# Gated cross-attention followed by a shared and routed mixture-of-experts layer

A Trainium2 kernel in raw Bass, and a series of changes to it. Each change is traced through the code, then its result is given.

The kernel works in three parts: it loads and splits constants and shared weights, loops over the batch for attention, shared experts and routing, and then loops over `NT` sorted tiles of `T` = 256 tokens for the routed experts. In the last loop the Sync queue loads `xt` and `raw`, the Tensor engine transposes into `x_bank`, the Vector queue scales into `xT`, and the pairs `xhi`/`xlo` and `whi`/`wlo` hold a rounded part and its remainder. Each of the M = 8 hidden chunks goes through an up chain, a Gelu, a second split and a down chain that trails by `LAG` = 4 chunks and accumulates in `y_bank`. Scalar scales the result by the gate into `yt`, and Pool adds it to the output with indirect DMAs. Many buffers alternate with the tile's parity, and counting semaphores such as `t_up`, `t_step`, `t_xraw`, `t_xhi` and `t_xlo` order the engines.

## The inputs

The reference program's inputs, by name, type and shape:

~~~text
x: float32 [8, 512, 256]
ctx_1024: float32 [8, 512, 256]
L0_xattn_igate_w: float32 [8, 768]
L0_xattn_igate_b: float32 [8]
L0_xattn_fgate_w: float32 [8, 768]
L0_xattn_fgate_b: float32 [8]
L0_xattn_ln_scale: float32 [256]
L0_ffn_g_shared: float32 [256]
L0_ffn_W1_s: float32 [2, 256, 1024]
L0_ffn_b1_s: float32 [2, 1024]
L0_ffn_W2_s: float32 [2, 1024, 256]
L0_ffn_b2_s: float32 [2, 256]
L0_ffn_g_routed: float32 [256]
L0_ffn_W1_r: float32 [8, 256, 1024]
L0_ffn_b1_r: float32 [8, 1024]
L0_ffn_W2_r: float32 [8, 1024, 256]
L0_ffn_b2_r: float32 [8, 256]
L0_ffn_centroids: float32 [256, 8]
~~~

## The kernel

This version passes the check below. Parts that the changes do not touch are left out, as marked.

~~~python
import concourse.bass as bass
from concourse import mybir
from contextlib import ExitStack
fp32 = mybir.dt.float32
fp32r = mybir.dt.float32r
bf16 = mybir.dt.bfloat16
i32 = mybir.dt.int32
ALU = mybir.AluOpType
ACT = mybir.ActivationFunctionType
AX = mybir.AxisListType
P = 128
LN_EPS = 1e-5
RMS_EPS = 1.1920928955078125e-07
NORM_EPS = 1e-6
MASKED = -1.0e30
def xattn_moe_kernel(nc, x, ctxt, ig_w, ig_b, fg_w, fg_b, ln_scale, g_s, W1_s, b1_s, W2_s, b2_s,
                     g_r, W1_r, b1_r, W2_r, b2_r, centroids, out):
    B, S, D = x.shape
    NH = ig_w.shape[0]
    DH = D // NH
    J = S // P
    KD = D // P
    HG = NH // KD
    NS, _, HID = W1_s.shape
    NE = W1_r.shape[0]
    M = HID // P
    VW = DH + 1
    HW = HG * VW
    PW = 3 * VW
    VPAD = 2
    C = B * J
    T = 256
    TJ = T // P
    TOPK = 2
    NT = (B * S * TOPK + NE * (T - 1)) // T
    NL = B * S // T
    SCALE = float(DH) ** -0.5
    IG, FG, TR = 0, 32, 64
    NR = 3
    HR = NR * NH
    KE = FG + HR
    CAP = B * S
    XW = D + 4
    RT = CAP // T
    xs_dram = nc.dram_tensor("sorted_tokens", [NE * CAP + T, XW], fp32).ap()
# ... lines 46 to 52 left out
    with whole:
        def sb(stack, name, shape, dt=fp32):
            return stack.enter_context(nc.sbuf_tensor(name, shape, dt))
        def sem(name):
            return whole.enter_context(nc.semaphore(name))
        psum = [whole.enter_context(nc.psum_tensor(f"bank{i}", [P, 512], fp32)) for i in range(8)]
# ... lines 59 to 63 left out
        A = lambda name, shape, dt=fp32: sb(stage_a, name, shape, dt)
# ... lines 65 to 78 left out
        WN = KD * HID
# ... lines 80 to 109 left out
        NPAIR = J * (J - 1) // 2
# ... lines 111 to 126 left out
        NHB = 3
        LAG = 2
# ... lines 129 to 132 left out
        JE = J * NE
# ... lines 134 to 158 left out
        LOADS = 3 + 4 * NR + 3 * NS
# ... lines 160 to 164 left out
        with nc.Block() as block:
            @block.sync
            def _(sp):
                sp.wait_ge(s_cpre, 1)
                loads = [
                    *[(gw_nat[IG + r * NH:IG + (r + 1) * NH, :], ig_w) for r in range(NR)],
                    *[(gw_nat[FG + r * NH:FG + (r + 1) * NH, :], fg_w) for r in range(NR)],
                    *[(ig_bias[r * NH:(r + 1) * NH, :], ig_b.rearrange("(h o) -> h o", o=1)) for r in range(NR)],
                    *[(fg_bias[FG + r * NH:FG + (r + 1) * NH, :], fg_b.rearrange("(h o) -> h o", o=1))
                      for r in range(NR)],
                    (lnsc[:, :], ln_scale.rearrange("(o d) -> o d", o=1).to_broadcast([P, D])),
                    (cent[:, :, :], centroids.rearrange("(k p) e -> p k e", p=P)),
                    *[(big[e][:, 0:WN].rearrange("p (k h) -> p k h", k=KD),
                       W1_s[e].rearrange("(k p) h -> p k h", p=P)) for e in range(NS)],
                    *[(big[e][:, WN:2 * WN].rearrange("p (m d) -> p m d", m=M),
                       W2_s[e].rearrange("(m p) d -> p m d", p=P)) for e in range(NS)],
                ]
                with nc.allow_non_contiguous_dma(reason="small transposed vectors"):
                    for n, (dst, src) in enumerate(loads):
                        sp.dma_start(dst, src).then_inc(s_load, 16)
                    sp.dma_start(gs_col[:, :], g_s.rearrange("(k p) -> p k", p=P)).then_inc(s_load, 16)
                    for e in range(NS):
                        sp.dma_start(b1s[:, e, :], b1_s[e, :].rearrange("(m p) -> p m", p=P)).then_inc(s_load, 16)
                assert len(loads) + 1 + NS == LOADS
                sp.wait_ge(s_load, 16 * (len(loads) + 1 + NS))
            @block.gpsimd
            def _(pool):
                nc.gpsimd.memset(ident[:, :], 0.0)
                nc.gpsimd.memset(negsel[:, :], 0.0)
# ... lines 194 to 221 left out
                nc.gpsimd.memset(eps[:, 1:2], RMS_EPS).then_inc(s_const, 1)
                pool.wait_ge(s_const, 1)
                nc.gpsimd.affine_select(out=ident[:, :], in_=ident[:, :], compare_op=ALU.not_equal, fill=1.0,
                                        base=0, pattern=[[-1, P]], channel_multiplier=1)
# ... lines 226 to 239 left out
                nc.gpsimd.memset(exp_lhs[0:HR, :], 1.0).then_inc(s_const, 1)
                pool.wait_ge(s_const, 2)
                for r in range(1, NR):
                    nc.gpsimd.affine_select(out=negsel[:, :], in_=negsel[:, :], compare_op=ALU.not_equal, fill=-1.0,
                                            base=-r * NH, pattern=[[-1, NH]], channel_multiplier=1)
                    nc.gpsimd.affine_select(out=pick_row[:, :], in_=pick_row[:, :], compare_op=ALU.not_equal, fill=1.0,
                                            base=-FG - r * NH, pattern=[[-1, NH]], channel_multiplier=1
                                            ).then_inc(s_const, 1)
                    pool.wait_ge(s_const, 2 + r)
                nc.gpsimd.affine_select(out=headmask[:, :], in_=headmask[:, :], compare_op=ALU.is_ge, fill=0.0,
                                        base=DH - 1, pattern=[[DH, HG]], channel_multiplier=-1)
                nc.gpsimd.affine_select(out=blockmask[:, :, :], in_=blockmask[:, :, :], compare_op=ALU.is_ge,
                                        fill=0.0, base=DH - 1, pattern=[[DH, HG], [0, VW]], channel_multiplier=-1)
                nc.gpsimd.tensor_copy(identb[:, :], ident[:, :])
                pool.wait_ge(s_wls, NS)
                nc.gpsimd.memset(spare[:, 0:J * NH * P], 0.0).then_inc(s_const, 1)
                pool.wait_ge(s_const, 5)
                for j in range(J):
                    last = nc.gpsimd.tensor_copy(exp_rhs[FG:KE, j, :, :],
# ... lines 259 to 261 left out
            def _(dve):
                nc.vector.memset(gw_nat, 0.0).then_inc(s_cpre, 1)
                nc.vector.memset(take_one[:, :], -1.0)
                nc.vector.memset(take_two[:, :], -1.0).then_inc(s_take, 1)
                dve.wait_ge(s_take, 1)
                for at in (IG, FG):
                    nc.vector.memset(take_one[at:at + NH, :], 0.0)
                    nc.vector.memset(take_two[at:at + 2 * NH, :], 0.0)
                dve.wait_ge(s_load, 16 * LOADS)
                dve.wait_ge(s_gwT, 1)
                pv = psum[0][:, 0:6 * KE].rearrange("p (n g) -> p n g", g=KE)
                nc.vector.tensor_copy(gate_w[:, :, :], pv[:, 0:2 * KD, :]).then_inc(s_cpre, 1)
                dve.wait_ge(s_cpre, 2)
                nc.vector.tensor_tensor(gate_w[:, KD:2 * KD, :], gate_w[:, KD:2 * KD, :], pv[:, 2 * KD:3 * KD, :],
                                        ALU.add).then_inc(s_cpre, 1)
                for e in range(NS):
                    dve.wait_ge(s_whs, e + 1)
                    nc.vector.tensor_tensor(wls[:, e, :], big[e][:, :], whs[:, e, :].bitcast(fp32), ALU.subtract
                                            ).then_inc(s_wls, 1)
            @block.scalar
            def _(sc):
                sc.wait_ge(s_load, 16 * LOADS)
                for e in range(NS):
                    nc.scalar.copy(whs[:, e, :], big[e][:, :]).then_inc(s_whs, 1)
            @block.tensor
            def _(pe):
                pe.wait_ge(s_load, 16 * LOADS)
                pe.wait_ge(s_const, 2)
                for n in range(3 * KD):
                    last = nc.tensor.transpose(psum[0][:, n * KE:(n + 1) * KE], gw_nat[:, n * P:(n + 1) * P],
                                               ident[0:KE, 0:KE])
                last.then_inc(s_gwT, 1)
# ... lines 294 to 316 left out
        OWN_FRONT, OWN_BACK, OWN_ROUTE = 25, 51, 21
        U = NS * M
        NW = (J - 1) * (J - 1) * NH
        ORDER = "S 0 H 0 U A 1 U F 1 U Q 2 U F 2 B U P 3 U 3 D U G T E U T U T U R V U V U V U R U W U X C U".split()
# ... lines 321 to 348 left out
        def passes(engine, parts):
            for _ in parts["front"](0):
                pass
            side_by_side(parts, -1, units=False)
            for b in range(B - 2):
                side_by_side(parts, b)
            side_by_side(parts, B - 2, front=False)
            side_by_side(parts, B - 1, back=False, front=False)
        class Steps:
            def __init__(self, engine, semaphore, i, n):
                self.engine, self.semaphore, self.first, self.n, self.k = engine, semaphore, i * n, n, 0
            def done(self, instruction):
                self.k += 1
                instruction.then_inc(self.semaphore, 1)
                self.engine.wait_ge(self.semaphore, self.first + self.k)
            def end(self):
                assert self.k == self.n, self.k
        with nc.Block() as block:
            @block.sync
            def _(sp):
                def load(dst, src, b, signal):
                    sp.dma_start(dst[:, :, :], src[b]).then_inc(signal, 16)
                load(xb, x_v, 0, s_x)
                load(cb, c_v, 0, s_c)
                load(xr, x_v, 0, s_xr)
                sp.dma_start(b2aug[0:NE, :], b2_r[:, :]).then_inc(s_b2, 16)
                sp.dma_start(b2aug[NE:NE + NS, :], b2_s[:, :]).then_inc(s_b2, 16)
                for b in range(1, B):
                    sp.wait_ge(q_ready, b)
                    load(xb, x_v, b, s_x)
                    sp.wait_ge(state_done, b)
                    load(cb, c_v, b, s_c)
                    sp.wait_ge(x1_ready, b)
                    load(xr, x_v, b, s_xr)
            @block.gpsimd
            def _(pool):
                def values(b):
                    pool.wait_ge(s_c, 16 * b + 16)
                    pool.wait_ge(qcT_ready, J * b + J)
                    nc.gpsimd.tensor_copy(vaug[:, :, 0:NH, 0:DH], cb[:, :, :].rearrange("p j (h e) -> p j h e", e=DH)
                                          ).then_inc(vaug_ready, 1)
                    for r in range(HG):
                        last = nc.gpsimd.tensor_scalar(qmask[:, 1, r, :], qcT[:, 1, :], headmask[:, r:r + 1], None,
                                                       ALU.mult)
                    last.then_inc(qmask_pool, 1)
                def weighted(b):
                    pool.wait_ge(eexp_ready, b + 1)
                    pool.wait_ge(vaug_ready, b + 1)
                    n = 0
                    for j in range(J - 1):
                        for i in range(j + 1):
                            w = eexp[:, (i * (J - 1) + j) * NH:(i * (J - 1) + j + 1) * NH]
                            last = nc.gpsimd.tensor_tensor(wv[:, n, :, :], vaug[:, i, 0:NH, :],
                                                           w.unsqueeze(2).to_broadcast([P, NH, VW]), ALU.mult)
                            n += 1
                    last.then_inc(wv_ready, 1)
                def scatter(b):
                    pool.wait_ge(slots_ready, b + 1)
                    if b == 0:
                        pool.wait_ge(s_fill, 16)
                    for j in range(J):
                        for k in range(TOPK):
                            nc.gpsimd.indirect_dma_start(
                                out=xs_pairs,
                                out_offset=bass.IndirectOffsetOnAxis(ap=slots[:, k, j:j + 1], axis=0),
                                in_=rowbuf[:, j, 2 * k:2 * k + D + 2], in_offset=None).then_inc(s_scat, 16)
                for b in range(2):
                    values(b)
                    weighted(b)
                for b in range(B):
                    scatter(b)
                    if b + 2 < B:
                        values(b + 2)
                        weighted(b + 2)
                pool.wait_ge(s_scat, 16 * TOPK * J * B)
            @block.scalar
            def _(sc):
                def front(b):
# ... lines 427 to 436 left out
                    own.done(nc.scalar.activation(f[:, 0, :], att_bank[3][FG:KE, :], ACT.Abs,
                                                  bias=fg_bias[FG:KE, :]))
                    own.done(nc.scalar.activation(f[:, 1, :], f[:, 0, :], ACT.Exp, scale=-1.0))
                    nc.scalar.activation(f[:, 0, :], f[:, 1, :], ACT.Ln, bias=1.0).then_inc(logsig_ready, 1)
                    own.end()
# ... lines 442 to 446 left out
                def back(b):
# ... lines 448 to 462 left out
                    for k in range(KD):
                        last = nc.scalar.copy(unT[:, k, :], att_bank[k][:, :])
                    last.then_inc(unT_ready, 1)
                    yield
                    yield
                def unit(b, k):
                    sc.wait_ge(up_done, U * b + k + 1)
                    if k >= NHB:
                        sc.wait_ge(unit_done, U * b + k - NHB + 1)
                    nc.scalar.activation(hraw[:, k % NHB, :], up_bank[k % 2][:, :], ACT.Gelu,
                                         bias=b1s[:, k // M, k % M:k % M + 1]).then_inc(gelu_done, 1)
                    sc.wait_ge(gelu_done, U * b + k + 1)
                    nc.scalar.copy(hhi[:, k % NHB, :], hraw[:, k % NHB, :]).then_inc(hhi_ready, 1)
                def finish(b):
                    sc.wait_ge(fin_ready, b + 1)
                    sc.dma_start(out_v[b], base[:, :, :]).then_inc(s_base_out, 16)
                def route(b):
                    sc.wait_ge(logit_read, b + 1)
                    nc.scalar.activation(prob[:, :, :], logits[:, :, :], ACT.Exp, scale=-1.0).then_inc(minus_exp, 1)
                    yield
                    yield
                    yield
                    sc.wait_ge(gT_done, b + 1)
                    nc.scalar.copy(gT[0:NE, :], att_bank[1][0:NE, :]).then_inc(gT_ready, 1)
                    yield
                    yield
# ... lines 489 to 491 left out
                def hand_over(b):
                    sc.wait_ge(xraw_ready, b + 1)
                    nc.scalar.copy(xhs[:, :, :], unT[:, :, :]).then_inc(xhs_ready, 1)
                passes(sc, {"front": front, "back": back, "unit": unit, "hand_over": hand_over,
                            "base": lambda b: None, "finish": finish, "route": route})
                sc.wait_ge(s_base_out, 16 * B)
            @block.vector
            def _(dve):
                ts, tt, stt = nc.vector.tensor_scalar, nc.vector.tensor_tensor, nc.vector.scalar_tensor_tensor
                def moments(own, src, bn6, mv):
                    for j in range(J):
                        last = nc.vector.bn_stats(bn6[:, j, :], src[:, j, :])
                    own.done(last)
                    for j in range(J):
                        last = nc.vector.bn_aggr(mv[:, j, :], bn6[:, j, :])
                    own.done(last)
                def rsqrt(own, v, e, nw):
                    own.done(ts(nw[:, 2, :], v, e, None, ALU.add))
                    own.done(ts(nw[:, 3, :].bitcast(i32), nw[:, 2, :].bitcast(i32), -0.5, float(0x5F3759DF),
                                ALU.mult, ALU.add))
                    for _ in range(3):
                        own.done(tt(nw[:, 0, :], nw[:, 3, :], nw[:, 3, :], ALU.mult))
                        own.done(stt(nw[:, 1, :], nw[:, 0, :], -0.5, nw[:, 2, :], ALU.mult, ALU.mult))
                        own.done(stt(nw[:, 3, :], nw[:, 1, :], 1.5, nw[:, 3, :], ALU.add, ALU.mult))
                def normed(dst, src, mv, nw):
                    for j in range(J):
                        last = ts(dst[:, j, :], src[:, j, :], mv[:, j, 0:1], nw[:, 3, j:j + 1],
                                  ALU.subtract, ALU.mult)
                    return last
                def front(b):
                    own = Steps(dve, chain_f, b, OWN_FRONT)
# ... lines 523 to 576 left out
                def back(b):
# ... lines 578 to 586 left out
                    for j in range(J):
# ... lines 588 to 600 left out
                        for g in range(KD):
                            pvv = att_bank[2 + g][:, 0:HG * PW].rearrange("p (h e) -> p h e", e=PW)[:, :, 0:VW]
                            dst = hn[:, j, g * HG:(g + 1) * HG, :]
                            if j > 0:
                                last = tt(dst, dst, pvv, ALU.add)
                            else:
                                last = nc.vector.tensor_copy(dst, pvv)
                        last.then_inc(hn_ready, 1)
# ... lines 609 to 650 left out
                def unit(b, k):
                    dve.wait_ge(hhi_ready, U * b + k + 1)
                    tt(hlo[:, k % NHB, :], hraw[:, k % NHB, :], hhi[:, k % NHB, :].bitcast(fp32), ALU.subtract
                       ).then_inc(hlo_ready, 1)
                def finish(b):
                    dve.wait_ge(unit_done, U * b + U)
                    dve.wait_ge(base_ready, b + 1)
                    for h in range(2):
                        last = tt(base[:, 2 * h:2 * h + 2, :], base[:, 2 * h:2 * h + 2, :],
                                  down_bank[h][:, :].rearrange("p (j d) -> p j d", d=D), ALU.add)
                    last.then_inc(fin_ready, 1)
                def hand_over(b):
                    dve.wait_ge(unT_ready, b + 1)
                    dve.wait_ge(logit_done, b + 1)
                    for k in range(KD):
                        last = ts(unT[:, k, :], unT[:, k, :], gs_col[:, k:k + 1], None, ALU.mult)
                    last.then_inc(xraw_ready, 1)
                    dve.wait_ge(xhs_ready, b + 1)
                    tt(xls[:, :, :], unT[:, :, :], xhs[:, :, :].bitcast(fp32), ALU.subtract).then_inc(xls_ready, 1)
                def to_add(b):
                    if b > 0:
                        dve.wait_ge(s_base_out, 16 * b)
                    else:
                        dve.wait_ge(s_fill, 16)
                    tt(base[:, :, :], x1[:, :, :], hh[:, :, :], ALU.add).then_inc(base_ready, 1)
# ... lines 676 to 735 left out
                def tables():
# ... lines 737 to 748 left out
                    own.done(nc.vector.tensor_tensor_scan(ends, zcol[:, :].to_broadcast([P, NE]), ntile, 0.0, ALU.add, ALU.add))
                    owner = spot[:, 256:256 + NT * NE].rearrange("p (n e) -> p n e", e=NE)
                    begun = spot[:, 640:640 + NT * NE].rearrange("p (n e) -> p n e", e=NE)
                    own_n, past, at = spot[:, 192:192 + NT], spot[:, 64:64 + NT], spot[:, 128:128 + NT]
                    own.done(tt(owner, numbers[:, :].unsqueeze(2).to_broadcast([P, NT, NE]),
                                ends.unsqueeze(1).to_broadcast([P, NT, NE]), ALU.is_ge))
                    nc.vector.tensor_reduce(own_n, owner, AX.X, ALU.add)
                    own.done(tt(begun, owner, ntile.unsqueeze(1).to_broadcast([P, NT, NE]), ALU.mult))
                    own.done(nc.vector.tensor_reduce(past, begun, AX.X, ALU.add))
                    own.done(stt(at, own_n, float(RT), numbers[:, :], ALU.mult, ALU.add))
# ... lines 759 to 761 left out
                    nc.vector.tensor_copy(tile_expert[:, :], own_n)
                    tt(owner, own_n.unsqueeze(2).to_broadcast([P, NT, NE]),
                       expert_no[:, :].unsqueeze(1).to_broadcast([P, NT, NE]), ALU.is_equal)
                    col, diag = spot[0:TJ * NE, 40:41], spot[0:TJ * NE, 48:48 + TJ * NE]
                    dve.wait_ge(absent_turned, 1)
# ... lines 767 to 777 left out
                    for h in range(TJ):
                        own.done(tt(begun, owner, least[:, h:h + 1, :].to_broadcast([P, NT, NE]), ALU.mult))
                        own.done(nc.vector.tensor_reduce(pad_token[:, :, h], begun, AX.X, ALU.add))
                    own.end()
# ... lines 782 to 784 left out
            def _(pe):
                mm, tr = nc.tensor.matmul, nc.tensor.transpose
                def front(b):
# ... lines 788 to 790 left out
                    pe.wait_ge(s_c, 16 * b + 16)
                    if not (isinstance(b, int) and b == 0):
                        pe.wait_ge(hn_ready, J * b)
                    if b > 1:
# ... lines 795 to 815 left out
                def back(b):
                    pe.wait_ge(wv_ready, b + 1)
                    if not (isinstance(b, int) and b == 0):
                        pe.wait_ge(logit_read, b)
                    for g in range(KD):
# ... lines 821 to 828 left out
                    for j in range(J):
                        cj = slice(j * P, (j + 1) * P)
                        if j > 0:
                            pe.wait_ge(hn_ready, J * b + j)
                        if j == 3 and b > 0:
                            pe.wait_ge(counts_read, b)
                        for g in range(KD):
# ... lines 836 to 876 left out
                def second(b, k):
                    pe.wait_ge(hlo_ready, U * b + k + 1)
                    e, m = k // M, k % M
                    wsl = slice(WN + m * D, WN + (m + 1) * D)
                    for j in range(J):
                        for t, (h, w) in enumerate(((hhi, whs), (hhi, wls), (hlo, whs))):
                            last = mm(down_bank[j // 2][:, (j % 2) * D:(j % 2 + 1) * D],
                                      h[:, k % NHB, j * P:(j + 1) * P], w[:, e, wsl],
                                      start=k == 0 and t == 0 and j % 2 == 0, stop=k == U - 1 and t == 2,
                                      skip_group_check=True)
                    last.then_inc(unit_done, 1)
                def unit(b, k):
# ... lines 889 to 893 left out
                    for c in range(KD):
                        wsl = slice(c * HID + m * P, c * HID + (m + 1) * P)
                        for t, (w, x_) in enumerate(((whs, xhs), (whs, xls), (wls, xhs))):
                            last = mm(up_bank[k % 2][:, :], w[:, e, wsl], x_[:, c, :],
                                      start=c == 0 and t == 0, stop=c == KD - 1 and t == 2)
                    last.then_inc(up_done, 1)
                    if k >= LAG:
                        second(b, k - LAG)
                    if k == U - 1:
                        for late in range(U - LAG, U):
                            second(b, late)
                def route(b):
# ... lines 906 to 939 left out
        NHB = 8
        LAG = 4
        Cc = lambda name, shape, dt=fp32: sb(stage_c, name, shape, dt)
        PIECE = 2 * WN // M
        NP1 = WN // PIECE
        gr_col = Cc("gr_col", [P, KD])
        raw = [Cc(f"raw_{i}", [P, 2 * WN]) for i in range(2)]
        whi = [Cc(f"whi_{i}", [P, 2 * WN], fp32r) for i in range(2)]
        wlo = [Cc(f"wlo_{i}", [P, 2 * WN], fp32r) for i in range(2)]
        b1 = [Cc(f"b1_{i}", [P, M]) for i in range(2)]
        xt = [Cc(f"xt_{i}", [P, TJ, XW]) for i in range(2)]
        NG = 4
        gate = [Cc(f"gate_{i}", [P, TJ]) for i in range(NG)]
        token = [Cc(f"token_{i}", [P, TJ], i32) for i in range(NG)]
        tokf = Cc("tokf", [P, TJ])
        padf = Cc("padf", [P, TJ])
        xT = Cc("xT", [P, KD, T])
        xhi = [Cc(f"xhi_{i}", [P, KD, T], fp32r) for i in range(2)]
        xlo = [Cc(f"xlo_{i}", [P, KD, T], fp32r) for i in range(2)]
        hraw = Cc("hraw", [P, NHB, T])
        hhi = Cc("hhi", [P, NHB, T], fp32r)
        hlo = Cc("hlo", [P, NHB, T], fp32r)
        yt = [Cc(f"yt_{i}", [P, TJ, D]) for i in range(2)]
        s_gr = sem("s_gr")
        t_x = [sem(f"t_x{i}") for i in range(2)]
        t_w1 = [sem(f"t_w1{i}") for i in range(2)]
        t_w2 = [sem(f"t_w2{i}") for i in range(2)]
        t_b1 = [sem(f"t_b1{i}") for i in range(2)]
        t_whi, t_wpool, t_wlo = sem("t_whi"), sem("t_wpool"), sem("t_wlo")
        t_tr, t_xraw, t_xhi, t_xlo = sem("t_tr"), sem("t_xraw"), sem("t_xhi"), sem("t_xlo")
        t_up, t_gelu, t_hhi, t_hlo, t_step = (sem(n) for n in ("t_up", "t_gelu", "t_hhi", "t_hlo", "t_step"))
        t_y = sem("t_y")
        t_meta, t_own, t_acc = sem("t_meta"), sem("t_own"), sem("t_acc")
        w1_v = W1_r.rearrange("e (k p) h -> e p k h", p=P)
        w2_v = W2_r.rearrange("e (m p) d -> e p m d", p=P)
        b1_v = b1_r.rearrange("e (m p) -> e p m", p=P)
        YB = TJ * D // 512
        NU = 4 // YB
        y_bank = [psum[NU + i * YB:NU + (i + 1) * YB] for i in range(2)]
        x_bank = psum[6:8]
        BY_POOL = (3, 7)
        def piece_of(m):
            return (m - LAG) % M, m >= LAG
        XSTEP = 3
        with nc.Block() as block:
            @block.sync
            def _(sp):
                with nc.allow_non_contiguous_dma(reason="a column per half"):
                    sp.dma_start(gr_col[:, :], g_r.rearrange("(k p) -> p k", p=P)).then_inc(s_gr, 16)
                def body(n, i, r):
                    e = sp.value_load(tile_expert[0:1, n:n + 1], min_val=0, max_val=NE - 1)
                    at = sp.value_load(tile_at[0:1, n:n + 1], min_val=0, max_val=NE * RT)
                    if n > 1:
                        sp.wait_ge(t_wlo, M * (n - 1))
                        sp.wait_ge(t_tr, n - 1)
                        sp.wait_ge(t_meta, n - 1)
                    sp.dma_start(xt[i][:, :, :], xs_v[bass.ds(at, 1)].rearrange("n p j d -> (n p) j d")).then_inc(t_x[i], 16)
                    sp.dma_start(raw[i][:, 0:WN].rearrange("p (k h) -> p k h", k=KD),
                                 w1_v[bass.ds(e, 1)].rearrange("e p k h -> (e p) k h")).then_inc(t_w1[i], 16)
                    sp.dma_start(raw[i][:, WN:2 * WN].rearrange("p (m d) -> p m d", m=M),
                                 w2_v[bass.ds(e, 1)].rearrange("e p m d -> (e p) m d")).then_inc(t_w2[i], 16)
                    if n > 1:
                        sp.wait_ge(t_gelu, M * (n - 1))
                    with nc.allow_non_contiguous_dma(reason="a bias column per hidden chunk"):
                        sp.dma_start(b1[i][:, :], b1_v[bass.ds(e, 1)].rearrange("e p m -> (e p) m")).then_inc(t_b1[i], 16)
                for n in range(NT):
                    body(n, n % 2, n // 2)
            @block.tensor
            def _(pe):
                def transposes(n, i, r):
                    pe.wait_ge(t_x[i], 16 * r + 16)
                    if n > 0:
                        pe.wait_ge(t_xraw, n)
                    for k in range(KD):
                        for j in range(TJ):
                            last = nc.tensor.transpose(x_bank[k][:, j * P:(j + 1) * P], xt[i][:, j, 2 + k * P:2 + (k + 1) * P],
                                                       ident[:, :])
                    last.then_inc(t_tr, 1)
                def second(n, i, m):
                    if m % 2 == 0:
                        pe.wait_ge(t_hhi, (M * n + m) // 2 + 1)
                        pe.wait_ge(t_hlo, (M * n + m) // 2 + 1)
                        pe.wait_ge(t_wlo, M * n + NP1 + m // 2 + 1)
                    if m == 0 and n > 1:
                        pe.wait_ge(t_y, n - 1)
                    h = m % NHB
                    wsl = slice(WN + m * D, WN + (m + 1) * D)
                    for j in range(TJ):
                        for t, (l, w) in enumerate(((hhi, whi), (hhi, wlo), (hlo, whi))):
                            last = nc.tensor.matmul(
                                y_bank[i][j * D // 512][:, (j * D) % 512:(j * D) % 512 + D], l[:, h, j * P:(j + 1) * P],
                                w[i][:, wsl], start=m == 0 and t == 0 and (j * D) % 512 == 0,
                                stop=m == M - 1 and t == 2, skip_group_check=True)
                    last.then_inc(t_step, 1)
                def body(n, i, r):
                    if n == 0:
                        transposes(0, 0, 0)
                    pe.wait_ge(t_xhi, n + 1)
                    pe.wait_ge(t_xlo, n + 1)
                    pe.wait_ge(t_wlo, M * n + NP1)
                    for m in range(M):
                        if not (n == 0 and m < NU):
                            pe.wait_ge(t_gelu, M * n + m - NU + 1)
                        ub = psum[m % NU]
                        for k in range(KD):
                            wsl = slice(k * HID + m * P, k * HID + (m + 1) * P)
                            for t, (w, x_) in enumerate(((whi, xhi), (whi, xlo), (wlo, xhi))):
                                last = nc.tensor.matmul(ub[:, 0:T], w[i][:, wsl], x_[i][:, k, :],
                                                        start=k == 0 and t == 0, stop=k == KD - 1 and t == 2)
                        last.then_inc(t_up, 1)
                        if m == XSTEP and n < NT - 1:
                            transposes(n + 1, 1 - i, r + i)
                        if m >= LAG:
                            second(n, i, m - LAG)
                        elif n > 0:
                            second(n - 1, 1 - i, M - LAG + m)
                    if n == NT - 1:
                        for m in range(M - LAG, M):
                            second(n, i, m)
                for n in range(NT):
                    body(n, n % 2, n // 2)
            @block.scalar
            def _(sc):
                def weights(n, i, r, m):
                    if m == 0:
                        sc.wait_ge(t_w1[i], 16 * r + 16)
                    if m == NP1:
                        sc.wait_ge(t_w2[i], 16 * r + 16)
                    if n > 1 and m == 0:
                        sc.wait_ge(t_step, M * (n - 1))
                    if m in BY_POOL:
                        return
                    psl = slice(m * PIECE, (m + 1) * PIECE)
                    nc.scalar.copy(whi[i][:, psl], raw[i][:, psl]).then_inc(t_whi, 1)
                def output(n, i, r):
                    sc.wait_ge(t_step, M * n + M)
                    sc.wait_ge(t_meta, n + 1)
                    if n > 1:
                        sc.wait_ge(t_acc, 16 * TJ * (n - 1))
                    for j in range(TJ):
                        last = nc.scalar.activation(yt[i][:, j, :], y_bank[i][j * D // 512][:, (j * D) % 512:(j * D) % 512 + D],
                                                    ACT.Copy, scale=gate[n % NG][:, j:j + 1])
                    last.then_inc(t_y, 1)
                def body(n, i, r):
                    if n == 0:
                        for m in range(M - LAG):
                            weights(0, 0, 0, m)
                    sc.wait_ge(t_b1[i], 16 * r + 16)
                    for m in range(M):
                        sc.wait_ge(t_up, M * n + m + 1)
                        if not (n == 0 and m < NHB):
                            sc.wait_ge(t_step, M * n + m - NHB + 1)
                        nc.scalar.activation(hraw[:, m % NHB, :], psum[m % NU][:, 0:T], ACT.Gelu,
                                             bias=b1[i][:, m:m + 1]).then_inc(t_gelu, 1)
                        if m % 2:
                            h = m % NHB
                            sc.wait_ge(t_gelu, M * n + m + 1)
                            nc.scalar.copy(hhi[:, h - 1:h + 1, :], hraw[:, h - 1:h + 1, :]).then_inc(t_hhi, 1)
                        if m == LAG and n > 0:
                            output(n - 1, 1 - i, r - 1 + i)
                        piece, ahead = piece_of(m)
                        if not ahead:
                            weights(n, i, r, piece)
                        elif n < NT - 1:
                            weights(n + 1, 1 - i, r + i, piece)
                    if n == NT - 1:
                        output(n, i, r)
                for n in range(NT):
                    body(n, n % 2, n // 2)
            @block.vector
            def _(dve):
                dve.wait_ge(s_gr, 16)
                def weights(n, i, m):
                    if m in BY_POOL:
                        dve.wait_ge(t_wpool, len(BY_POOL) * n + BY_POOL.index(m) + 1)
                    else:
                        dve.wait_ge(t_whi, (M - len(BY_POOL)) * n + m + 1 - sum(q < m for q in BY_POOL))
                    psl = slice(m * PIECE, (m + 1) * PIECE)
                    nc.vector.tensor_tensor(wlo[i][:, psl], raw[i][:, psl], whi[i][:, psl].bitcast(fp32),
                                            ALU.subtract).then_inc(t_wlo, 1)
                def tokens(n, i):
                    dve.wait_ge(t_tr, n + 1)
                    if n > 0:
                        dve.wait_ge(t_xlo, n)
                    for k in range(KD):
                        last = nc.vector.tensor_scalar(xT[:, k, :], x_bank[k][:, 0:T], gr_col[:, k:k + 1], None, ALU.mult)
                    last.then_inc(t_xraw, 1)
                def tokens_low(n, i):
                    dve.wait_ge(t_xhi, n + 1)
                    nc.vector.tensor_tensor(xlo[i][:, :, :], xT[:, :, :], xhi[i][:, :, :].bitcast(fp32),
                                            ALU.subtract).then_inc(t_xlo, 1)
                def owners(n, i):
                    dve.wait_ge(t_tr, n + 1)
                    if n >= NG:
                        dve.wait_ge(t_acc, 16 * TJ * (n - NG + 1))
                    x_, f = xt[i], XW - 1
                    nc.vector.tensor_tensor(gate[n % NG][:, :].unsqueeze(2), x_[:, :, 0:1], x_[:, :, f:f + 1], ALU.add)
                    nc.vector.tensor_tensor(tokf[:, :].unsqueeze(2), x_[:, :, 1:2], x_[:, :, f - 1:f], ALU.add).then_inc(t_own, 1)
                    dve.wait_ge(t_own, 2 * n + 1)
                    nc.vector.scalar_tensor_tensor(padf[:, :], tokf[:, :], 0.0, pad_token[:, n, :],
                                                   ALU.is_equal, ALU.mult).then_inc(t_own, 1)
                    dve.wait_ge(t_own, 2 * n + 2)
                    nc.vector.scalar_tensor_tensor(token[n % NG][:, :], tokf[:, :], -1.0, padf[:, :], ALU.add, ALU.add
                                                   ).then_inc(t_meta, 1)
                def body(n, i, r):
                    if n == 0:
                        tokens(0, 0)
                        tokens_low(0, 0)
                        for m in range(M - LAG):
                            weights(0, 0, m)
                        owners(0, 0)
                    for m in range(M):
                        if m % 2:
                            h = m % NHB
                            dve.wait_ge(t_hhi, (M * n + m) // 2 + 1)
                            nc.vector.tensor_tensor(hlo[:, h - 1:h + 1, :], hraw[:, h - 1:h + 1, :],
                                                    hhi[:, h - 1:h + 1, :].bitcast(fp32), ALU.subtract).then_inc(t_hlo, 1)
                        piece, ahead = piece_of(m)
                        if not ahead:
                            weights(n, i, piece)
                        elif n < NT - 1:
                            weights(n + 1, 1 - i, piece)
                        if n < NT - 1:
                            if m == XSTEP:
                                tokens(n + 1, 1 - i)
                            if m == M - 2:
                                tokens_low(n + 1, 1 - i)
                            if m == M - 1:
                                owners(n + 1, 1 - i)
                for n in range(NT):
                    body(n, n % 2, n // 2)
            @block.gpsimd
            def _(pool):
                def weights(n, i, r, m):
                    pool.wait_ge(t_w1[i] if m < NP1 else t_w2[i], 16 * r + 16)
                    if n > 1:
                        pool.wait_ge(t_step, M * (n - 1))
                    psl = slice(m * PIECE, (m + 1) * PIECE)
                    nc.gpsimd.tensor_copy(whi[i][:, psl], raw[i][:, psl]).then_inc(t_wpool, 1)
                def tokens(n, i):
                    if n > 1:
                        pool.wait_ge(t_up, M * (n - 1))
                    pool.wait_ge(t_xraw, n + 1)
                    nc.gpsimd.tensor_copy(xhi[i][:, :, :], xT[:, :, :]).then_inc(t_xhi, 1)
                def add_up(n, i):
                    pool.wait_ge(t_y, n + 1)
                    pool.wait_ge(t_meta, n + 1)
                    if n > 0:
                        pool.wait_ge(t_acc, 16 * TJ * n)
                    for j in range(TJ):
                        nc.gpsimd.indirect_dma_start(
                            out=out_r, out_offset=bass.IndirectOffsetOnAxis(ap=token[n % NG][:, j:j + 1], axis=0),
                            in_=yt[i][:, j, :], in_offset=None, compute_op=ALU.add).then_inc(t_acc, 16)
                def body(n, i, r):
                    if n == 0:
                        tokens(0, 0)
                        weights(0, 0, 0, BY_POOL[0])
                        weights(0, 0, 0, BY_POOL[1])
                    if n < NT - 1:
                        tokens(n + 1, 1 - i)
                        weights(n + 1, 1 - i, r + i, BY_POOL[0])
                    if n > 0:
                        add_up(n - 1, 1 - i)
                    if n < NT - 1:
                        weights(n + 1, 1 - i, r + i, BY_POOL[1])
                    else:
                        add_up(n, i)
                for n in range(NT):
                    body(n, n % 2, n // 2)
                pool.wait_ge(t_acc, 16 * TJ * NT)
        stage_c.close()
_INS = ['x', 'ctx_1024', 'L0_xattn_igate_w', 'L0_xattn_igate_b', 'L0_xattn_fgate_w', 'L0_xattn_fgate_b',
        'L0_xattn_ln_scale', 'L0_ffn_g_shared', 'L0_ffn_W1_s', 'L0_ffn_b1_s', 'L0_ffn_W2_s', 'L0_ffn_b2_s',
        'L0_ffn_g_routed', 'L0_ffn_W1_r', 'L0_ffn_b1_r', 'L0_ffn_W2_r', 'L0_ffn_b2_r', 'L0_ffn_centroids']
def kernel(**inputs):
    import numpy as _np
    import concourse.bacc as _bacc
    from concourse import mybir as _mybir
    from concourse.bass_utils import run_bass_kernel_spmd as _run
    nc = _bacc.Bacc("TRN2", target_bir_lowering=False, num_devices=1)
    arrays, args = {}, []
    for name in _INS:
        a = _np.ascontiguousarray(inputs[name])
        arrays[f"in_{name}_dram"] = a
        args.append(nc.dram_tensor(f"in_{name}_dram", a.shape, _mybir.dt.from_np(a.dtype), kind="ExternalInput").ap())
    o = nc.dram_tensor("out_0_dram", inputs['x'].shape, _mybir.dt.float32, kind="ExternalOutput").ap()
    xattn_moe_kernel(nc, *args, o)
    r = _run(nc, [arrays], core_ids=[0])
    return r.results[0]["out_0_dram"]
~~~

## The check

Each version is built for the chip and then run in the instruction-level simulator with its race detector on. The run must end, and the outputs must be finite and agree with the reference within bounds. A version can fail by a data race (a PSUM bank conflict among them), a semaphore race, a deadlock, NaN or inf, wrong values, a read of memory that it has not written, or a refusal by the build. The simulator fills memory that was never written with NaN and refuses most reads of bytes that still belong to an earlier tile.

## Change 1, to the kernel above

~~~diff
--- before.py
+++ after.py
@@ -1071,6 +1071,9 @@
                         return
                     psl = slice(m * PIECE, (m + 1) * PIECE)
                     nc.scalar.copy(whi[i][:, psl], raw[i][:, psl]).then_inc(t_whi, 1)
+                def tokens(n, i):
+                    sc.wait_ge(t_xraw, n + 1)
+                    nc.scalar.copy(xhi[i][:, :, :], xT[:, :, :]).then_inc(t_xhi, 1)
                 def output(n, i, r):
                     sc.wait_ge(t_step, M * n + M)
                     sc.wait_ge(t_meta, n + 1)
@@ -1082,6 +1085,7 @@
                     last.then_inc(t_y, 1)
                 def body(n, i, r):
                     if n == 0:
+                        tokens(0, 0)
                         for m in range(M - LAG):
                             weights(0, 0, 0, m)
                     sc.wait_ge(t_b1[i], 16 * r + 16)
@@ -1095,6 +1099,8 @@
                             h = m % NHB
                             sc.wait_ge(t_gelu, M * n + m + 1)
                             nc.scalar.copy(hhi[:, h - 1:h + 1, :], hraw[:, h - 1:h + 1, :]).then_inc(t_hhi, 1)
+                        if m == LAG and n < NT - 1:
+                            tokens(n + 1, 1 - i)
                         if m == LAG and n > 0:
                             output(n - 1, 1 - i, r - 1 + i)
                         piece, ahead = piece_of(m)
@@ -1176,11 +1182,6 @@
                         pool.wait_ge(t_step, M * (n - 1))
                     psl = slice(m * PIECE, (m + 1) * PIECE)
                     nc.gpsimd.tensor_copy(whi[i][:, psl], raw[i][:, psl]).then_inc(t_wpool, 1)
-                def tokens(n, i):
-                    if n > 1:
-                        pool.wait_ge(t_up, M * (n - 1))
-                    pool.wait_ge(t_xraw, n + 1)
-                    nc.gpsimd.tensor_copy(xhi[i][:, :, :], xT[:, :, :]).then_inc(t_xhi, 1)
                 def add_up(n, i):
                     pool.wait_ge(t_y, n + 1)
                     pool.wait_ge(t_meta, n + 1)
@@ -1192,11 +1193,9 @@
                             in_=yt[i][:, j, :], in_offset=None, compute_op=ALU.add).then_inc(t_acc, 16)
                 def body(n, i, r):
                     if n == 0:
-                        tokens(0, 0)
                         weights(0, 0, 0, BY_POOL[0])
                         weights(0, 0, 0, BY_POOL[1])
                     if n < NT - 1:
-                        tokens(n + 1, 1 - i)
                         weights(n + 1, 1 - i, r + i, BY_POOL[0])
                     if n > 0:
                         add_up(n - 1, 1 - i)
~~~

The rounding copy from `xT` into `xhi` moves from the Pool queue to the Scalar queue, where it runs at `m == LAG` without the former wait on `t_up`. Two things are to be checked: whether every matmul that reads the old `xhi[1 - i]` has finished before `tokens` overwrites it, and whether the Scalar queue's wait on `t_xraw` can always be met by the work ahead of it.

In pass n, `tokens(n + 1, 1 - i)` overwrites the `xhi` buffer of tile n - 1, whose last up chain brings `t_up` to M * n. At `m == LAG` the Scalar queue is already behind `sc.wait_ge(t_up, M * n + m + 1)`, a count of M * n + 5. The Trainium skill, page "TensorE: Matmul & The Clock Gate", states that matmuls complete in program order, so the old reads have ended. `tokens_low` rewrites `xlo[1 - i]` only after `t_xhi`, so it inherits that order. `xT` is rewritten only after `t_xlo`, hence after the copy.

For `t_xraw`, the Vector queue must pass `m == XSTEP`, which is 3. It needs the `t_hhi` pair that Scalar issues at m = 3, piece 6 from Scalar at m = 2, piece 7 from Pool, and `t_tr` from the transposes behind up chain 3. Those transposes and their load wait only for counts of earlier tiles or chunks. All of this lies ahead of m = 4. For tile 0, Vector's first call needs only `s_gr` and the first transposes. The wait is always met.

Verdict: it passes the check.

Result: the version passed the check.

## Change 2, on top of change 1

This one passes the check and is taken as given; some later changes start from it.

~~~diff
--- before.py
+++ after.py
@@ -1182,6 +1182,11 @@
                         pool.wait_ge(t_step, M * (n - 1))
                     psl = slice(m * PIECE, (m + 1) * PIECE)
                     nc.gpsimd.tensor_copy(whi[i][:, psl], raw[i][:, psl]).then_inc(t_wpool, 1)
+                def tokens(n, i):
+                    if n > 1:
+                        pool.wait_ge(t_up, M * (n - 1))
+                    pool.wait_ge(t_xraw, n + 1)
+                    nc.gpsimd.tensor_copy(xhi[i][:, :, :], xT[:, :, :]).then_inc(t_xhi, 1)
                 def add_up(n, i):
                     pool.wait_ge(t_y, n + 1)
                     pool.wait_ge(t_meta, n + 1)
~~~

## Change 3, on top of change 2

~~~diff
--- before.py
+++ after.py
@@ -1085,7 +1085,6 @@
                     last.then_inc(t_y, 1)
                 def body(n, i, r):
                     if n == 0:
-                        tokens(0, 0)
                         for m in range(M - LAG):
                             weights(0, 0, 0, m)
                     sc.wait_ge(t_b1[i], 16 * r + 16)
@@ -1099,8 +1098,6 @@
                             h = m % NHB
                             sc.wait_ge(t_gelu, M * n + m + 1)
                             nc.scalar.copy(hhi[:, h - 1:h + 1, :], hraw[:, h - 1:h + 1, :]).then_inc(t_hhi, 1)
-                        if m == LAG and n < NT - 1:
-                            tokens(n + 1, 1 - i)
                         if m == LAG and n > 0:
                             output(n - 1, 1 - i, r - 1 + i)
                         piece, ahead = piece_of(m)
@@ -1198,9 +1195,11 @@
                             in_=yt[i][:, j, :], in_offset=None, compute_op=ALU.add).then_inc(t_acc, 16)
                 def body(n, i, r):
                     if n == 0:
+                        tokens(0, 0)
                         weights(0, 0, 0, BY_POOL[0])
                         weights(0, 0, 0, BY_POOL[1])
                     if n < NT - 1:
+                        tokens(n + 1, 1 - i)
                         weights(n + 1, 1 - i, r + i, BY_POOL[0])
                     if n > 0:
                         add_up(n - 1, 1 - i)
~~~

The calls of `tokens` are removed from the Scalar queue and placed in the Pool queue's `body`, ahead of its `weights` calls. Two things are to be checked: whether the Pool queue's waits on `t_up` and `t_xraw` protect `xhi` and `xT` for every tile, and whether `t_xhi` is incremented once for each tile, in time for `tokens_low` and the Tensor queue.

For tile n + 1, Pool's `tokens` waits for `t_up` at M * n, the count that the last up chain of tile n - 1 brings; that tile was the last reader of the same `xhi` buffer, and matmuls complete in program order. Tiles 0 and 1 skip the wait and meet fresh buffers. `pool.wait_ge(t_xraw, n + 1)` orders the read of `xT` after Vector's write. Vector rewrites `xT` only after `t_xlo`, raised by a `tokens_low` that itself waited on `t_xhi`, so Pool's read has ended.

Scalar's definition stays but has no call. Pool calls once before the loop step and once in each pass n < NT - 1, which makes NT increments for NT tiles. In pass n, Pool reaches its call behind pass n - 1, where `add_up(n - 2)` needs `t_y` from Scalar's output of that pass and `weights` needs `t_step` of tile n - 2. Vector raises `t_xraw` at `m == XSTEP`, after piece 7, which Pool issued earlier. `tokens_low` at `m == M - 2` and the next tile's matmuls come after, so both receive their count.

Verdict: it passes the check.

Result: the version passed the check.

## Change 4, on top of change 1

~~~diff
--- before.py
+++ after.py
@@ -1010,6 +1010,7 @@
                     pe.wait_ge(t_x[i], 16 * r + 16)
                     if n > 0:
                         pe.wait_ge(t_xraw, n)
+                        pe.wait_ge(t_xhi, n)
                     for k in range(KD):
                         for j in range(TJ):
                             last = nc.tensor.transpose(x_bank[k][:, j * P:(j + 1) * P], xt[i][:, j, 2 + k * P:2 + (k + 1) * P],
@@ -1099,7 +1100,7 @@
                             h = m % NHB
                             sc.wait_ge(t_gelu, M * n + m + 1)
                             nc.scalar.copy(hhi[:, h - 1:h + 1, :], hraw[:, h - 1:h + 1, :]).then_inc(t_hhi, 1)
-                        if m == LAG and n < NT - 1:
+                        if m == XSTEP and n < NT - 1:
                             tokens(n + 1, 1 - i)
                         if m == LAG and n > 0:
                             output(n - 1, 1 - i, r - 1 + i)
~~~

The Scalar queue's copy into `xhi` moves from `m == LAG` to `m == XSTEP`, and `transposes` gains a wait on `t_xhi`. Two things are to be checked: whether the Vector queue can reach the `t_xraw` increment without work that the Scalar queue issues after its wait, and whether the `t_xhi` count that `transposes` waits for has always been produced by work ahead of it.

At `m == XSTEP`, which is 3, Scalar has issued the `hhi` pair of chunks 2 and 3 before it calls `tokens(n + 1, 1 - i)`. To raise `t_xraw`, Vector needs that pair and the pieces of m = 0 to 3. `piece_of` makes these 4, 5, 6 and 7; Scalar issues 4 to 6 at m = 0 to 2, and 7 lies in `BY_POOL`, so it comes from Pool. Vector also needs `t_tr` of the transposes behind up chain 3, whose `t_gelu` count M * n closes the previous tile, and `t_xlo` from its own earlier pass. None of this is issued after Scalar's wait. The old `xhi[1 - i]` is free, since Scalar has waited for `t_up` at M * n + 4.

`transposes(n + 1, 1 - i, r + i)` asks for `t_xhi` at n + 1. The call before the loop gives 1, and pass n - 1 gives n + 1. Tensor's `body` has already waited for `pe.wait_ge(t_xhi, n + 1)` at its start, ahead of these transposes. The new wait is met on arrival, so no circle closes.

Verdict: it passes the check.

Result: the version passed the check.

## Change 5, on top of change 2

~~~diff
--- before.py
+++ after.py
@@ -1176,12 +1176,6 @@
                     body(n, n % 2, n // 2)
             @block.gpsimd
             def _(pool):
-                def weights(n, i, r, m):
-                    pool.wait_ge(t_w1[i] if m < NP1 else t_w2[i], 16 * r + 16)
-                    if n > 1:
-                        pool.wait_ge(t_step, M * (n - 1))
-                    psl = slice(m * PIECE, (m + 1) * PIECE)
-                    nc.gpsimd.tensor_copy(whi[i][:, psl], raw[i][:, psl]).then_inc(t_wpool, 1)
                 def tokens(n, i):
                     if n > 1:
                         pool.wait_ge(t_up, M * (n - 1))
@@ -1198,15 +1192,12 @@
                             in_=yt[i][:, j, :], in_offset=None, compute_op=ALU.add).then_inc(t_acc, 16)
                 def body(n, i, r):
                     if n == 0:
-                        weights(0, 0, 0, BY_POOL[0])
-                        weights(0, 0, 0, BY_POOL[1])
+                        tokens(0, 0)
                     if n < NT - 1:
-                        weights(n + 1, 1 - i, r + i, BY_POOL[0])
+                        tokens(n + 1, 1 - i)
                     if n > 0:
                         add_up(n - 1, 1 - i)
-                    if n < NT - 1:
-                        weights(n + 1, 1 - i, r + i, BY_POOL[1])
-                    else:
+                    if n == NT - 1:
                         add_up(n, i)
                 for n in range(NT):
                     body(n, n % 2, n // 2)
~~~

The Pool queue's `weights` function and its calls are removed, and calls of the Pool queue's `tokens` take their place. Two things are to be checked: whether each piece in `BY_POOL` is still written to `whi` and signalled to the Vector queue's `weights` through `t_wpool`, and whether `xhi` has one writer and `t_xhi` one increment for each tile.

`BY_POOL` is (3, 7). Scalar's `weights` leaves these pieces at `if m in BY_POOL:`, and Pool's copies into `whi` are gone, so nobody writes them and `t_wpool` stays 0. Vector's `weights(0, 0, 3)` asks for `len(BY_POOL) * n + BY_POOL.index(m) + 1`, which is 1, and could never pass. That is a fault, but Vector reaches it only behind `tokens_low(0, 0)`, which waits for `t_xhi` at 1.

Scalar still calls `tokens(0, 0)` before its loop and `tokens(n + 1, 1 - i)` at `m == LAG`; Pool now calls its own for the same tiles. Each tile has two writers of `xhi` and two increments of `t_xhi`. For tile 0, Vector's `tokens` raises `t_xraw` to 1. This releases `sc.wait_ge(t_xraw, n + 1)` and `pool.wait_ge(t_xraw, n + 1)` alike, and Pool skips its `t_up` wait because n is 0. Both copy `xT` into `xhi[0]`, and no semaphore leads from one to the other.

The two writes race at once, before the starved `t_wpool` wait can park the queues.

Verdict: it fails with a data race.

Result: the version failed with a data race.

~~~text
RaceCondition: Single-core race (core 0)
WRITE(xhi_0) without proper synchronization with prior op WRITE(xhi_0) which is Activation instruction #436, but this WRITE is only synchronized with Activation instructions through #435.
Prior Instruction I-14598 : ACT TensorCopy wait:S[t_xraw]>=1 out=[dt.float32r@xhi_0_set:[[512, 128], [1, 512]]] in=[dt.float32@xT_set:[[512, 128], [1, 512]]]  update:S[t_xhi]++1
Current Instruction I-17979 :  PL TensorCopy wait:S[t_xraw]>=1 out=[dt.float32r@xhi_0_set:[[512, 128], [1, 512]]] in=[dt.float32@xT_set:[[512, 128], [1, 512]]]  update:S[t_xhi]++1
~~~
